# A change to a kernel

A Trainium2 kernel in raw Bass. Each change is traced through the code before it is run; then its result is given, and at the end why.

## The inputs

From the reference program:

~~~python
kernel_name = 'mk_adaln_d2_jaxref_r8_3ce3ea'
~~~

The reference program's inputs, by name, type and shape:

~~~text
L0_attn_x: float32 [16, 256, 128]
L0_attn_Wq: float32 [128, 128]
L0_attn_bq: float32 [128]
L0_attn_Wk: float32 [128, 128]
L0_attn_bk: float32 [128]
L0_attn_Wv: float32 [128, 128]
L0_attn_bv: float32 [128]
L0_attn_Wpos: float32 [128, 128]
L0_attn_Wout: float32 [128, 128]
L0_attn_bout: float32 [128]
L0_attn_u_bias: float32 [16, 8]
L0_attn_v_bias: float32 [16, 8]
L0_attn_ln_gamma: float32 [128]
L0_attn_ln_beta: float32 [128]
L0_ffn_router_w: float32 [8, 128]
L0_ffn_w_gate: float32 [8, 256, 128]
L0_ffn_w_up: float32 [8, 256, 128]
L0_ffn_w_down: float32 [8, 128, 256]
L0_c: float32 [16, 128]
L0_wmod: float32 [128, 768]
L1_attn_wq: float32 [128, 128]
L1_attn_bq: float32 [128]
L1_attn_wk: float32 [128, 128]
L1_attn_bk: float32 [128]
L1_attn_wv: float32 [128, 128]
L1_attn_bv: float32 [128]
L1_attn_wo: float32 [128, 128]
L1_attn_bo: float32 [128]
L1_ffn_w_gate: float32 [352, 128]
L1_ffn_w_up: float32 [352, 128]
L1_ffn_w_down: float32 [128, 352]
L1_c: float32 [16, 128]
L1_wmod: float32 [128, 768]
~~~

## The kernel

This version passes the check below. Parts that the changes do not touch are left out, as marked.

~~~python
from contextlib import ExitStack
import numpy as np
import concourse.bass as bass
from concourse import mybir
F32 = mybir.dt.float32
F16 = mybir.dt.float16
I32 = mybir.dt.int32
ALU = mybir.AluOpType
ACT = mybir.ActivationFunctionType
AX_X = mybir.AxisListType.X
B, T, D = 16, 256, 128
H, DH = 16, 8
N = B * T
NT = N // 128
IL = 128 // B
G, Q = 4, 4
HID, E = 256, 8
FF = 352
NPOS = 2 * T - 1
SCALE = float(DH) ** -0.5
C_EXP, C_POS, C_BD, C_ID, C_VEC, C_ROWB, C_TOT = 0, 512, 1024, 1152, 1280, 1288, 1304
R_SHIFT = 24
def shape_constants():
    c = np.zeros((128, C_TOT), np.float32)
    for g in range(G):
        for q in range(Q):
            for p in range(3):
                for d in range(DH):
                    c[(g * Q + q) * DH + d, C_EXP + g * 128 + 32 * q + DH * p + d] = 1.0
    pos = np.arange(T, dtype=np.float32)[:, None]
    div = np.exp(np.arange(0, D, 2, dtype=np.float32) * np.float32(-np.log(10000.0) / D))
    ang = (pos * div).astype(np.float32)
    near = np.stack([np.sin(ang), np.cos(ang)], -1).reshape(T, D)
    far = np.stack([np.sin(-ang), np.cos(-ang)], -1).reshape(T, D)
    c[:, C_POS:C_POS + NPOS] = np.concatenate([near[::-1], far[1:]], 0).T
    r = np.arange(128)
    c[:, C_BD:C_BD + 128] = (r[:, None] // DH == r[None, :] // DH)
    c[:, C_ID:C_ID + 128] = np.eye(128)
    c[:, C_VEC + 0] = (r % 32 // DH == 2)
    c[:, C_VEC + 1] = (r % 32 // DH == 1)
    c[:, C_VEC + 2] = (r % 32 == R_SHIFT)
    c[:, C_ROWB:C_ROWB + B] = (r[:, None] // DH == np.arange(B)[None, :])
    return c
class Chain:
    def __init__(self, eng, sem):
        self.eng, self.sem, self.n, self.base = eng, sem, 0, 0
    def __call__(self, ins):
        self.n += 1
        ins.then_inc(self.sem, 1)
# ... lines 50 to 55 stand in the diff
    def sem(name):
        return outer.enter_context(nc.semaphore(name))
    with outer:
        R1 = sb("R1", [128, N], F32, outer)
        R2M = sb("R2M", [128, (H + 1) * 2 * B * DH], F32, outer)
# ... lines 61 to 64 left out
        ROWB = sb("ROWB", [128, B], F16, outer)
# ... lines 66 to 69 left out
        LN = sb("LN", [128, 6, NT], F32, outer)
        PS = outer.enter_context(nc.psum_tensor("PS", [128, 8, 512], F32))
        banks = [PS[:, i, :] for i in range(8)]
        ST = [PS[:, 0:2, :], PS[:, 2:4, :]]
        PV = banks[6][:, 0:2 * B * (DH + 1)].rearrange("p (n e) -> p n e", e=DH + 1)
# ... lines 75 to 80 stand in the diff
        BVR = sb("BVR", [128, 128], F32, at)
        BOUT = sb("BOUT", [128, 128], F32, at)
        WVT = sb("WVT", [128, 128], F32, at)
        WOT = sb("WOT", [128, 128], F32, at)
        NW = 128 + 128 + 8
        WE = sb("WE", [128, G, NW], F32, at)
        WCUR = sb("WCUR", [128, NW], F32, at)
        PT = sb("PT", [128, G, 512], F16, at)
        QV = sb("QV", [128, N], F16, at)
        QU = sb("QU", [128, N], F16, at)
        KS = sb("KS", [128, N], F16, at)
        MH = sb("MH", [128, 2, 512], F16, at)
        P = [sb(f"P{j}", [128, N], F32, at) for j in range(2)]
        XP = [sb(f"XP{j}", [128, N], F16, at) for j in range(2)]
        XC = [sb(f"XC{j}", [128, N], F16, at) for j in range(2)]
        KC = [sb(f"KC{j}", [128, 4, T], F16, at) for j in range(2)]
        TB = [sb(f"TB{j}", [128, 512], F16, at) for j in range(2)]
        YP = sb("YP", [128, N], F16, at)
        YC = [sb(f"YC{j}", [128, N], F16, at) for j in range(2)]
        TM = sb("TM", [128, 512], F16, at)
# ... lines 101 to 107 stand in the diff
        WN = P[1][:, 512 + 12 * D:512 + 17 * D].rearrange("p (w d) -> p w d", w=5)
        HN = P[0][:, :].rearrange("p (n d) -> p n d", n=NT)
        XL = P[0][:, :].rearrange("p (n d) -> p n d", n=NT)
        at.close()
        mo = ExitStack()
        HN1 = sb("HN1", [128, NT, D], F32, mo)
        WGN = sb("WGN", [128, 16, 128], F32, mo)
        WUN = sb("WUN", [128, 16, 128], F32, mo)
        WDN = sb("WDN", [128, 16, 128], F32, mo)
# ... lines 117 to 137 left out
        QT = sb("QT", [128, N], F32, l1)
# ... lines 139 to 154 left out
        SG1 = [sb(f"SG1{j}", [128, FF], F32, ff) for j in range(2)]
        HQ = [sb(f"HQ{j}", [128, FF], F32, ff) for j in range(2)]
        XT = [sb(f"XT{j}", [128, 128], F32, ff) for j in range(2)]
        HT = [sb(f"HT{j}", [128, 3, 128], F32, ff) for j in range(2)]
        YO = [sb(f"YO{j}", [128, 128], F32, ff) for j in range(2)]
# ... lines 160 to 166 stand in the diff
        pe_prep, prep_done = sem("pe_prep"), sem("prep_done")
        h_ready, t_done, t_evac = sem("h_ready"), sem("t_done"), sem("t_evac")
        var_ready, rstd_ready = sem("var_ready"), sem("rstd_ready")
        we_ready, wcur_ready = sem("we_ready"), sem("wcur_ready")
        proj, mh_ready, stage, v_mm, v_done = (sem(s) for s in ("proj", "mh_ready", "stage", "v_mm", "v_done"))
        x_ready, zeroed = sem("x_ready"), sem("zeroed")
        y_ready = [sem(f"y_ready{p}") for p in range(2)]
        max_mm, max_done, tr_done, neg_ready, rc_ready = (sem(s) for s in (
            "max_mm", "max_done", "tr_done", "neg_ready", "rc_ready"))
        neg_in = [sem(f"neg_in{i}") for i in range(2)]
        st_mm, exp_done, pv_mm, norm_done = (sem(s) for s in ("st_mm", "exp_done", "pv_mm", "norm_done"))
        o_tr, o_ev, o_mm, o_add = (sem(s) for s in ("o_tr", "o_ev", "o_mm", "o_add"))
        ld_xl, ld_moe, ld_l1, ld_ff = (sem(s) for s in ("ld_xl", "ld_moe", "ld_l1", "ld_ff"))
        m_tr, m_ev, lg_mm, cmb = sem("m_tr"), sem("m_ev"), sem("lg_mm"), sem("cmb")
        gu_mm, sg_done, h_done, y_mm, acc_done = (sem(s) for s in ("gu_mm", "sg_done", "h_done", "y_mm", "acc_done"))
        l_q, l_ex, l_qd, l_kv, l_kvd, l_kk, l_kkd = (sem(s) for s in (
            "l_q", "l_ex", "l_qd", "l_kv", "l_kvd", "l_kk", "l_kkd"))
        l_nd, l_ndd, l_o, l_od = (sem(s) for s in ("l_nd", "l_ndd", "l_o", "l_od"))
        f_w, f_tr, f_ev, f_gu, f_sg, f_h, f_ht, f_hv, f_y, f_out = (sem(s) for s in (
            "f_w", "f_tr", "f_ev", "f_gu", "f_sg", "f_h", "f_ht", "f_hv", "f_y", "f_out"))
        f_st = [sem(f"f_st{u}") for u in range(2)]
# ... lines 188 to 193 stand in the diff
                sp.dma_start(R2[B * l:B * (l + 1), :, :], x_tok[l]).then_inc(ld_x, 16)
            sp.dma_start(CON[:, :], consts).then_inc(ld_con, 16)
            for l in range(2):
                sp.dma_start(CTR[0:16, l, :], a[f"L{l}_c"]).then_inc(ld_c, 16)
                sp.dma_start(WMOD[l], a[f"L{l}_wmod"]).then_inc(ld_c, 16)
            for i, w in enumerate(("Wq", "Wk", "Wv", "Wpos", "Wout")):
                sp.dma_start(WN[:, i, :], a["L0_attn_" + w]).then_inc(ld_w, 16)
            for i, v in enumerate(("bq", "bk", "u_bias", "v_bias", "ln_gamma", "ln_beta")):
                src = a["L0_attn_" + v]
                src = src.rearrange("(p o) -> p o", o=1) if len(src.shape) == 1 else \
                    src.rearrange("h (d o) -> (h d) o", o=1)
# ... lines 205 to 247 stand in the diff
            sp.wait_ge(norm_done, H + 1)
            for l in range(IL):
                sp.dma_start(XL[B * l:B * (l + 1), :, :], x_tok[l]).then_inc(ld_xl, 16)
            sp.wait_ge(o_add, 8)
# ... lines 252 to 257 left out
            for i, w in enumerate(("wq", "wk", "wv", "wo")):
                sp.dma_start(L1W[:, i, :], a["L1_attn_" + w]).then_inc(ld_l1, 16)
            sp.dma_start(BQ1[:, :], a["L1_attn_bq"].rearrange("(p o) -> p o", o=1)).then_inc(ld_l1, 16)
            sp.dma_start(BKV[:, 0:128], a["L1_attn_bk"].partition_broadcast(128)).then_inc(ld_l1, 16)
# ... lines 262 to 268 stand in the diff
                sp.dma_start(FN[:, at0:at0 + 256].rearrange("p (c d) -> p c d", c=2),
                             src[0:256, :].rearrange("(c p) d -> p c d", p=128)).then_inc(ld_ff, 16)
                sp.dma_start(FN[0:96, at0 + 256:at0 + 384], src[256:FF, :]).then_inc(ld_ff, 16)
            sp.dma_start(FN[:, 768:768 + FF], a["L1_ffn_w_down"]).then_inc(ld_ff, 16)
            for u in range(2):
                sp.sem_inc(f_st[u], 16 * IL)
            with sp.Fori(0, NT // 2) as m:
                for u in range(2):
                    sp.wait_ge(f_out, 2 * m + u + 3)
                    for l in range(IL):
                        sp.dma_start(out_tok[l][:, 2 * m + u, :], YO[u][B * l:B * (l + 1), :]).then_inc(f_st[u], 16)
            for u in range(2):
# ... lines 281 to 338 stand in the diff
            gp.wait_ge(acc_done, 2 + 8 * E)
            gp.memset(VN[:, :, :, 128:130], 1.0).then_inc(pool, 1)
            inverse_root(4)
            gp.wait_ge(l_od, 8)
            gp.memset(FN[:, :], 0.0).then_inc(zeroed, 1)
            inverse_root(5)
            gp.wait_ge(t_evac, 32)
            with gp.Fori(0, NT // 2) as m:
                for u in range(2):
                    n = 2 * m + u
                    gp.wait_ge(f_gu, n + 1)
                    gp.tensor_copy(XT[u][:, :], R1[:, bass.ds(128 * n, 128)]).then_inc(f_xt, 1)
        @block.scalar
        def _(act):
            A = nc.scalar.activation
            act.sem_inc(exp_done, 2)
            act.wait_ge(pe_prep, 1)
            for l in range(2):
                A(CTR[:, l, 0:16], banks[l][:, 0:16], ACT.Silu).then_inc(act_s, 1)
            act.wait_ge(ld_col, 128)
            for c in range(8):
                act.wait_ge(t_done, c + 1)
                A(R1[:, 512 * c:512 * c + 512], banks[4 + c % 2][:, :], ACT.Identity,
                  bias=COL[:, 5:6], scale=COL[:, 4:5]).then_inc(t_evac, 1)
# ... lines 363 to 397 stand in the diff
                A(w[:, 4 * (c % 4):4 * (c % 4) + 4, :], banks[c % 2][:, :].rearrange("p (w i) -> p w i", w=4),
                  ACT.Copy).then_inc(m_ev, 1)
            act.wait_ge(m_tr, 13)
            A(RT[:, :], banks[0][:, 0:E], ACT.Copy).then_inc(m_ev, 1)
            for c in range(8):
                act.wait_ge(t_done, 8 + c + 1)
                A(R1[:, 512 * c:512 * c + 512], banks[4 + c % 2][:, :], ACT.Copy).then_inc(t_evac, 1)
            act.wait_ge(gap_ready, 1)
            A(M1[2][:, :, :], M1[2][:, :, :], ACT.Exp).then_inc(cmb, 1)
            with act.Fori(0, 8) as tc:
                for k in range(16):
                    act.wait_ge(gu_mm, 16 * tc + k + 1)
                    act.wait_ge(h_done, 16 * tc + k + 1)
                    A(SG[k % 2][:, :], banks[k % 2][:, :], ACT.Silu).then_inc(sg_done, 1)
            for c in range(8):
                act.wait_ge(t_done, 16 + c + 1)
                A(R1[:, 512 * c:512 * c + 512], banks[4 + c % 2][:, :], ACT.Copy).then_inc(t_evac, 1)
            act.wait_ge(ld_l1, 128)
            for c in range(8):
# ... lines 417 to 419 left out
                A(EX[c % 2][:, :], banks[c % 2][:, :], ACT.Exp, bias=BQ1[:, 0:1]).then_inc(l_ex, 1)
            for c in range(16):
# ... lines 422 to 425 left out
                A(EX[c % 2][:, 0:256].rearrange("p (j d) -> p j d", j=2), KN[:, c, :, :], ACT.Exp).then_inc(l_ex, 1)
            for c in range(8):
                act.wait_ge(t_done, 24 + c + 1)
                A(R1[:, 512 * c:512 * c + 512], banks[4 + c % 2][:, :], ACT.Copy).then_inc(t_evac, 1)
            act.sem_inc(f_hv, 4)
            with act.Fori(0, NT // 2) as m:
                for u in range(2):
                    act.wait_ge(f_gu, 2 * m + u + 3)
                    A(SG1[u][:, :], banks[2 * u][:, 0:FF], ACT.Silu).then_inc(f_sg, 1)
                for u in range(2):
# ... lines 436 to 438 left out
                    A(HT[u][:, 0:2, :], banks[4 + u][:, 0:256].rearrange("p (c t) -> p c t", c=2), ACT.Copy).then_inc(f_hv, 1)
                    A(HT[u][0:96, 2, :], banks[4 + u][0:96, 256:384], ACT.Copy).then_inc(f_hv, 1)
        @block.tensor
        def _(pe):
            mm, tr = nc.tensor.matmul, nc.tensor.transpose
            pe.sem_inc(st_mm, 1)
# ... lines 445 to 449 left out
            pe.wait_ge(prep_done, 1)
# ... lines 451 to 455 left out
            tr(banks[6][:, 0:128], WN[:, 2, :], ident)
            tr(banks[6][:, 128:256], WN[:, 4, :], ident).then_inc(pe_prep, 1)
            pe.wait_ge(prep_done, 2)
            mm(banks[0], WN[:, 0, :], CON[:, C_EXP:C_EXP + 512], start=True, stop=True)
            mm(banks[1], WN[:, 1, :], CON[:, C_EXP:C_EXP + 512], start=True, stop=True)
            mm(banks[2], WN[:, 3, :], CON[:, C_EXP:C_EXP + 512], start=True, stop=True)
            for g in range(G):
                last = mm(banks[7][:, 3 * g:3 * g + 3], CON[:, C_EXP + 128 * g:C_EXP + 128 * g + 128],
                          VEC3[:, :], start=True, stop=True)
            last.then_inc(pe_prep, 1)
            pe.wait_ge(prep_done, 3)
            for g in range(G):
                last = mm(banks[g][:, 0:NPOS], WPE[:, 128 * g:128 * g + 128], CON[:, C_POS:C_POS + NPOS],
                          start=True, stop=True)
            last.then_inc(pe_prep, 1)
            def transposes(k, src):
                for c in range(8):
# ... lines 473 to 475 left out
                    for j in range(4):
                        last = tr(banks[4 + c % 2][:, 128 * j:128 * j + 128], src[:, 4 * c + j, :], ident)
# ... lines 478 to 480 left out
            pe.wait_ge(prep_done, 4)
            for c in range(8):
                if c >= 2:
                    pe.wait_ge(v_done, c - 1)
                for j in range(4):
                    b, jt = 2 * c + j // 2, j % 2
                    last = mm(banks[6 + c % 2][:, 128 * j:128 * j + 128],
                              R1_bi[:, b, 128 * jt:128 * jt + 128], WVT[:, :], start=True, stop=True)
# ... lines 489 to 549 stand in the diff
            def context(h, jt, part, parts, src=None):
                if part == 0 and src is None:
                    pe.wait_ge(exp_done, 8 * h + 4 * (jt + 1) + 2)
                    if jt == 0:
                        pe.wait_ge(norm_done, h + 1)
                src = P[jt] if src is None else src
                todo = list(range(2 * B))[32 * part // parts:32 * (part + 1) // parts]
                for n in todo:
                    it, b = n // B, n % B
                    last = mm(PV[:, n, :], src[:, b * T + it * 128:b * T + it * 128 + 128],
                              V[:, b, jt, h + 1, :], start=(jt == 0 and n == 0), stop=(jt == 1),
                              skip_group_check=True)
# ... lines 562 to 570 stand in the diff
                    h = g * Q + q
                    if q == 3 and not last:
# ... lines 573 to 594 stand in the diff
            context(H - 1, 1, 0, 1)
            pe.wait_ge(norm_done, H + 1)
            for c in range(8):
                if c >= 2:
                    pe.wait_ge(o_ev, c - 1)
                for j in range(4):
                    n = (c // 4) * B + 4 * (c % 4) + j
                    last = tr(banks[c % 2][:, 128 * j:128 * j + 128], CTX[:, n, 1:, :], ident)
                last.then_inc(o_tr, 1)
            pe.wait_ge(o_ev, 8)
            for c in range(8):
                if c >= 2:
                    pe.wait_ge(o_add, c - 1)
                for j in range(4):
                    n = 4 * c + j
                    last = mm(banks[2 + c % 2][:, 128 * j:128 * j + 128], R1[:, 128 * n:128 * n + 128], WOT[:, :],
# ... lines 611 to 613 left out
            for c in range(12):
                if c >= 2:
                    pe.wait_ge(m_ev, c - 1)
                src = (WGN, WUN, WDN)[c // 4]
                for j in range(4):
                    last = tr(banks[c % 2][:, 128 * j:128 * j + 128], src[:, 4 * (c % 4) + j, :], ident)
                last.then_inc(m_tr, 1)
            pe.wait_ge(m_ev, 11)
            tr(banks[0][:, 0:E], RN[:, :], ident[0:E, 0:E]).then_inc(m_tr, 1)
# ... lines 623 to 625 left out
            for n in range(NT):
                last = mm(banks[6][:, E * n:E * n + E], R1[:, 128 * n:128 * n + 128], RT[:, :], start=True, stop=True)
            last.then_inc(lg_mm, 1)
            def experts_up(tc, k):
# ... lines 630 to 632 left out
                mm(banks[2 + k % 2], WUT[:, k, :], x, start=True, stop=True).then_inc(gu_mm, 1)
# ... lines 634 to 653 left out
            for c in range(8):
                if c >= 2:
                    pe.wait_ge(l_qd, c - 1)
                mm(banks[c % 2], L1W[:, 0, :], R1[:, 512 * c:512 * c + 512], start=True, stop=True).then_inc(l_q, 1)
# ... lines 658 to 733 left out
        def _(ve):
            TT, TS, STT = nc.vector.tensor_tensor, nc.vector.tensor_scalar, nc.vector.scalar_tensor_tensor
# ... lines 736 to 740 left out
            def normalise(k, src, dst, ready, scale=None, shift=None):
# ... lines 742 to 751 left out
                STT(LN[:, 1, :], LN[:, 1, :], 1.0 / D, LN[:, 4, :], ALU.mult, ALU.add).then_inc(var_ready, 1)
# ... lines 753 to 757 left out
                if scale is not None:
                    step(last)
                    for c in range(8):
                        t = dst[:, 4 * c:4 * c + 4, :]
                        step(TT(t, t, scale.unsqueeze(1).to_broadcast([128, 4, D]), ALU.mult))
                        TT(t, t, shift.unsqueeze(1).to_broadcast([128, 4, D]), ALU.add).then_inc(ready, 1)
# ... lines 764 to 767 left out
            last.then_inc(prep_done, 1)
# ... lines 769 to 784 left out
            nc.vector.tensor_copy(VEC3[:, 2:3], COL[:, 1:2]).then_inc(prep_done, 1)
# ... lines 786 to 789 left out
            nc.vector.tensor_copy(ROWB[:, :], CON[:, C_ROWB:C_ROWB + B])
            TS(WE[:, :, 0:128], banks[0].rearrange("p (g c) -> p g c", g=G), SCALE, None, ALU.mult)
            nc.vector.tensor_copy(WE[:, :, 128:256], banks[1].rearrange("p (g c) -> p g c", g=G))
            step(nc.vector.tensor_copy(WPE, banks[2]))
            step(nc.vector.tensor_copy(WE[:, :, 256:259], banks[7][:, 0:12].rearrange("p (g c) -> p g c", g=G)))
            step(TS(WE[:, :, 258:259], WE[:, :, 258:259], vec[:, 2:3], None, ALU.add))
            for kind in range(3):
                m = 1 if kind == 2 else 0
                TS(WE[:, :, 259 + kind:260 + kind], WE[:, :, 256 + kind:257 + kind], vec[:, m:m + 1], None, ALU.mult)
            nc.vector.tensor_copy(WE[:, :, 262:264], vec[:, 0:2].unsqueeze(1).to_broadcast([128, G, 2])).then_inc(we_ready, 1)
            nc.vector.memset(V[:, :, :, 0, :], 1.0)
            nc.vector.memset(V[:, :, :, 1:, DH:DH + 1], 1.0).then_inc(prep_done, 1)
            ve.wait_ge(pe_prep, 5)
            for g in range(G):
                step(TS(MH[:, g % 2, 0:NPOS], banks[g][:, 0:NPOS], vec[:, 1:2], None, ALU.mult))
                last = TT(PT[:, g, 0:NPOS], banks[g][:, 0:NPOS], MH[:, g % 2, 0:NPOS], ALU.subtract)
                step(last)
            nc.vector.memset(P[1][:, :], 1.0).then_inc(prep_done, 1)
# ... lines 808 to 811 left out
            for c in range(8):
                ve.wait_ge(v_mm, c + 1)
                TT(V[:, 2 * c:2 * c + 2, :, 1:, 0:DH],
                   banks[6 + c % 2].rearrange("p (b j h e) -> p b j h e", b=2, j=2, e=DH),
                   BVR[:, :].rearrange("p (h e) -> p h e", e=DH).unsqueeze(1).unsqueeze(1).to_broadcast([128, 2, 2, H, DH]),
                   ALU.add).then_inc(v_done, 1)
            ve.wait_ge(prep_done, 4)
            ve.wait_ge(v_done, 8)
# ... lines 820 to 885 stand in the diff
            normalise_context(H - 1)
            def add_projection(c, bank, bias, gate, x, done):
                t4 = bank.rearrange("p (n d) -> p n d", n=4)
                s = TMP[:, :].rearrange("p (n d) -> p n d", n=4)
                if c:
                    ve.wait_ge(done, c)
                step(TT(s, t4, bias.unsqueeze(1).to_broadcast([128, 4, D]), ALU.add))
                step(TT(s, s, gate.unsqueeze(1).to_broadcast([128, 4, D]), ALU.mult))
                TT(R2[:, 4 * c:4 * c + 4, :], s, x[:, 4 * c:4 * c + 4, :], ALU.add).then_inc(done, 1)
# ... lines 895 to 905 left out
            def best(src, onehot, top, rank):
                step(nc.vector.tensor_reduce(top[:, :, 0], src[:, :, :], AX_X, ALU.max))
                step(TT(onehot[:, :, :], src[:, :, :], top[:, :, :].to_broadcast(wide), ALU.is_ge))
                step(TT(LG[2][:, :, :], onehot[:, :, :], RANK[:, :, :], ALU.mult))
                step(nc.vector.tensor_reduce(rank[:, :, 0], LG[2][:, :, :], AX_X, ALU.max))
                step(TT(onehot[:, :, :], LG[2][:, :, :], rank[:, :, :].to_broadcast(wide), ALU.is_equal))
            best(LG[0], LG[1], M1[0], M1[1])
            step(STT(LG[0][:, :, :], LG[1][:, :, :], -3.0e38, LG[0][:, :, :], ALU.mult, ALU.add))
            best(LG[0], LG[3], M1[2], M1[3])
            TT(M1[2][:, :, :], M1[2][:, :, :], M1[0][:, :, :], ALU.subtract).then_inc(gap_ready, 1)
            ve.wait_ge(cmb, 1)
            step(TS(M1[4][:, :, :], M1[2][:, :, :], 1.0, None, ALU.add))
# ... lines 918 to 932 left out
            with ve.Fori(0, 8) as tc:
                nc.vector.tensor_copy(CMBT[:, :, :], CMB[:, bass.ds(4 * tc, 4), :]).then_inc(cmbt, 1)
                ve.wait_ge(cmbt, 3 * tc + 1)
                for e in range(E):
                    for k in (2 * e, 2 * e + 1):
# ... lines 938 to 940 left out
                        TT(HB[k % 4][:, :], SG[k % 2][:, :], banks[2 + k % 2], ALU.mult).then_inc(h_done, 1)
# ... lines 942 to 945 left out
                TT(ACC2[:, :, :], ACC[:, :, :], MOD[0][:, 5, :].unsqueeze(1).to_broadcast([128, 4, D]), ALU.mult).then_inc(cmbt, 1)
                ve.wait_ge(cmbt, 3 * tc + 2)
                x4 = R2[:, bass.ds(4 * tc, 4), :]
                TT(x4, x4, ACC2[:, :, :], ALU.add).then_inc(cmbt, 1)
# ... lines 950 to 952 left out
            def feature_map(dst, e, r, done):
                STT(dst, e, 1.0, r, ALU.min, ALU.add).then_inc(done, 1)
# ... lines 955 to 958 left out
            def keys_values(b):
                ve.wait_ge(l_kv, b + 1)
                kv = banks[2 + b % 2].rearrange("p (j s d) -> p j s d", j=2, s=2)
                for s, dst in enumerate((KN[:, b, :, :], VN[:, b, :, 0:128])):
                    TT(dst, kv[:, :, s, :], BKV[:, 128 * s:128 * s + 128].unsqueeze(1).to_broadcast([128, 2, 128]),
                       ALU.add).then_inc(l_kvd, 1)
# ... lines 965 to 976 left out
            for b in range(B):
                ve.wait_ge(l_kkm, b + 1)
                TT(KVM[:, b, :], banks[4 + b % 2][:, 0:128], blockdiag, ALU.mult).then_inc(l_kkd, 1)
                TS(KSM[:, b, :], blockdiag, banks[4 + b % 2][:, 128:129], None, ALU.mult).then_inc(l_kkd, 1)
            for c in range(8):
# ... lines 982 to 986 left out
                TT(R1_bi[:, 2 * c:2 * c + 2, :], banks[c % 2].rearrange("p (b i) -> p b i", b=2),
                   ZR[:, :].rearrange("p (b i) -> p b i", b=2), ALU.mult).then_inc(l_ndd, 1)
# ... lines 989 to 1024 left out
            with ve.Fori(0, NT // 2) as m:
# ... lines 1026 to 1028 left out
                for u in range(2):
# ... lines 1030 to 1032 left out
                    TT(HQ[u][:, :], SG1[u][:, :], banks[2 * u + 1][:, 0:FF], ALU.mult).then_inc(f_h, 1)
# ... lines 1034 to 1037 left out
                for u in range(2):
# ... lines 1039 to 1042 left out
                    TT(YO[u][:, :], QS[2][:, 128 * u:128 * u + 128], R2[:, n, :], ALU.add).then_inc(f_out, 1)
# ... lines 1044 to 1062 left out
~~~

## The check

Each version is built for the chip and then run in the instruction-level simulator with its race detector on. The run must end, and the outputs must be finite and agree with the reference within bounds. A version can fail by a data race, a semaphore race, a deadlock, NaN or inf, wrong values, a read of memory that it has not written, or a refusal by the build. The simulator fills memory that was never written with NaN and refuses most reads of bytes that still belong to an earlier tile.

## Change 1, to the kernel above

~~~diff
--- before.py
+++ after.py
@@ -50,6 +50,8 @@
         self.eng.wait_ge(self.sem, self.base + self.n)
 def adaln_program(nc, a, out):
     consts = nc.inline_tensor(shape_constants(), name="shape_constants").ap()
+    keys_d = nc.dram_tensor("keys_high", [Q, DH, N], F16, kind="Internal").ap()
+    pos_d = nc.dram_tensor("positions_split", [128, G, 512], F16, kind="Internal").ap()
     outer = ExitStack()
     def sb(name, shape, dt, ctx):
         return ctx.enter_context(nc.sbuf_tensor(name, shape, dt))
@@ -75,6 +77,7 @@
         ident = CON[:, C_ID:C_ID + 128]
         blockdiag = CON[:, C_BD:C_BD + 128]
         R1_bi = R1[:, :].rearrange("p (i b) -> p b i", b=B)
+        R1_bsa = R1[:, :].rearrange("p (a s b) -> p b s a", s=8, b=B)
         at = ExitStack()
         COL = sb("COL", [128, 8], F32, at)
         CTR = sb("CTR", [128, 2, 128], F32, at)
@@ -101,7 +104,7 @@
         KM = [sb(f"KM{j}", [128, T], F16, at) for j in range(2)]
         V = sb("V", [128, B, 2, H + 1, DH + 1], F32, at)
         MX = [sb(f"MX{j}", [128, 32], F32, at) for j in range(2)]
-        NEG = [sb(f"NEG{j}", [16, 128], F16, at) for j in range(2)]
+        NEG = [sb(f"NEG{j}", [128, 16], F16, at) for j in range(2)]
         RC = sb("RC", [128, 2 * B], F32, at)
         WPE = P[1][:, 0:512]
         WMOD = [P[1][:, 512 + 6 * D * l:512 + 6 * D * (l + 1)] for l in range(2)]
@@ -160,7 +163,7 @@
         ff.close()
         ld_x, ld_con, ld_w, ld_c, ld_col = (sem(s) for s in ("ld_x", "ld_con", "ld_w", "ld_c", "ld_col"))
         dve, pool, act_s, pe_s = sem("dve_step"), sem("pool_step"), sem("act_step"), sem("pe_step")
-        yc_masked = sem("yc_masked")
+        keys_out, pos_out, xc_ready = sem("keys_out"), sem("pos_out"), sem("xc_ready")
         cmbt, loop_dve = sem("cmbt"), sem("loop_dve")
         loop_per = [0]
         pre_ready, gap_ready, l_kkm, f_xt, f_q = (sem(s) for s in ("pre_ready", "gap_ready", "l_kkm", "f_xt", "f_q"))
@@ -188,6 +191,9 @@
         block = outer.enter_context(nc.Block())
         x_tok = a["L0_attn_x"].rearrange("b (n l) d -> l b n d", l=IL)
         out_tok = out.rearrange("b (n l) d -> l b n d", l=IL)
+        def projection(c):
+            kind, chunk = (c % 2, c // 2) if c < 16 else (2, c - 8)
+            return kind, chunk, banks[4 + chunk % 2]
         @block.sync
         def _(sp):
             for l in range(IL):
@@ -205,43 +211,42 @@
                 sp.dma_start(COL[:, i:i + 1], src).then_inc(ld_col, 16)
             for dst, v in ((BVR, "bv"), (BOUT, "bout")):
                 sp.dma_start(dst[:, :], a["L0_attn_" + v].partition_broadcast(128)).then_inc(ld_col, 16)
-            yp_dst = YP[:, :].rearrange("p (a s b) -> p s a b", s=8, b=B)
-            qv_src = QV[:, :].rearrange("p (a s b) -> p s a b", s=8, b=B)
-            def operands_for_maximum(h, g, q, head_group):
-                lo, src = 64 * (q % 2), 32 * q
+            def keys_to_dram(g):
+                sp.wait_ge(stage, 24 * (g + 1))
+                for q in range(Q):
+                    sp.dma_start(keys_d[q], KS[32 * q:32 * q + DH, :]).then_inc(keys_out, 16)
+            def operands_for_maximum(g, q):
+                p, src, done = q % 2, slice(32 * q, 32 * q + 8), y_ready[q % 2]
                 for s in range(8):
-                    rows = slice(lo + 8 * s, lo + 8 * s + 8)
-                    sp.dma_start(yp_dst[rows, s], qv_src[src:src + 8, s]).then_inc(y_ready[q % 2], 16)
-                    sp.dma_start(TM[rows, 0:504], PT[src:src + 8, head_group, 7 - s:511 - s]).then_inc(y_ready[q % 2], 16)
+                    rows = slice(64 * p + 8 * (7 - s), 64 * p + 8 * (7 - s) + 8)
+                    sp.dma_start(YP[rows, :].rearrange("p (b s a) -> p s b a", b=B, s=8)[:, s],
+                                 QV[src, :].rearrange("p (b s a) -> p s b a", b=B, s=8)[:, s]).then_inc(done, 16)
+                pos = pos_d[src, g, :]
+                window = bass.AP(pos.tensor, pos.offset, [[1, 8], [G * 512, DH], [1, 504]])
+                sp.dma_start(TM[64 * p:64 * p + 64, 0:504], window).then_inc(done, 16)
                 for b in range(B):
-                    rows = slice(8 * b, 8 * b + 8)
-                    sp.dma_start(YC[q % 2][rows, :], QU[src:src + 8, :]).then_inc(y_ready[q % 2], 16)
-                    sp.dma_start(KM[q % 2][rows, :], KS[src:src + 8, b * T:(b + 1) * T]).then_inc(y_ready[q % 2], 16)
-            def shift_rows(n, q, half):
-                sp.wait_ge(neg_ready, 2 * n + half + 1)
-                row = XC[q % 2][R_SHIFT:R_SHIFT + 1, half * 2048:(half + 1) * 2048]
-                sp.dma_start(row.rearrange("p (a m) -> p a m", a=16), NEG[half][:, :]).then_inc(neg_in[half], 16)
-            sp.wait_ge(zeroed, 6)
-            sp.wait_ge(stage, 24)
-            for q in range(2):
-                operands_for_maximum(q, 0, q, 0)
-            shift_rows(0, 0, 0)
-            shift_rows(0, 0, 1)
+                    cols = slice(b * T, b * T + T)
+                    sp.dma_start(YC[p][8 * b:8 * b + 8, cols], QU[src, cols]).then_inc(done, 16)
+                sp.wait_ge(keys_out, 64 * (g + 1))
+                sp.dma_start(KM[p][:, :], keys_d[q].rearrange("d (b j) -> b d j", b=B)).then_inc(done, 16)
+            sp.wait_ge(prep_done, 4)
+            sp.dma_start(pos_d[:, :, 0:NPOS], PT[:, :, 0:NPOS]).then_inc(pos_out, 16)
+            sp.wait_ge(pos_out, 16)
+            sp.wait_ge(zeroed, 8)
+            keys_to_dram(0)
+            operands_for_maximum(0, 0)
+            operands_for_maximum(0, 1)
             def group(g, last):
                 for q in range(Q):
                     h = g * Q + q
                     if q < 2:
                         sp.wait_ge(max_mm, 16 * (h + 1))
-                        operands_for_maximum(h + 2, g, q + 2, g)
+                        operands_for_maximum(g, q + 2)
                     elif q == 3 and not last:
                         sp.wait_ge(max_mm, 16 * (h + 1))
-                        sp.wait_ge(stage, 24 * (g + 2))
-                        operands_for_maximum(h + 1, g, 0, g + 1)
-                        operands_for_maximum(h + 2, g, 1, g + 1)
-                    if q < 3 or not last:
-                        sp.wait_ge(st_mm, 8 * h + 1)
-                        shift_rows(h + 1, (q + 1) % 4, 0)
-                        shift_rows(h + 1, (q + 1) % 4, 1)
+                        keys_to_dram(g + 1)
+                        operands_for_maximum(g + 1, 0)
+                        operands_for_maximum(g + 1, 1)
             with sp.Fori(0, G - 1) as g:
                 group(g, False)
             group(G - 1, True)
@@ -262,7 +267,7 @@
             sp.dma_start(BKV[:, 128:256], a["L1_attn_bv"].partition_broadcast(128)).then_inc(ld_l1, 16)
             sp.dma_start(BO1[:, :], a["L1_attn_bo"].partition_broadcast(128)).then_inc(ld_l1, 16)
             sp.wait_ge(l_od, 8)
-            sp.wait_ge(zeroed, 7)
+            sp.wait_ge(zeroed, 9)
             for k, w in enumerate(("gate", "up")):
                 src = a["L1_ffn_w_" + w]
                 at0 = 384 * k
@@ -281,58 +286,26 @@
                 sp.wait_ge(f_st[u], 16 * IL * (NT // 2 + 1))
         @block.gpsimd
         def _(gp):
-            for i, t in enumerate((XP[0], XP[1], XC[0], XC[1], YP)):
+            for t in (XP[0], XP[1], XC[0], XC[1], YP, YC[0], YC[1]):
                 gp.memset(t[:, :], 0.0).then_inc(zeroed, 1)
             gp.memset(LN[:, 5, :], -0.5).then_inc(zeroed, 1)
             def inverse_root(n):
                 gp.wait_ge(var_ready, n)
                 if n == 1:
-                    gp.wait_ge(zeroed, 6)
+                    gp.wait_ge(zeroed, 8)
                 gp.tensor_tensor(LN[:, 2, :], LN[:, 1, :], LN[:, 5, :], ALU.pow).then_inc(rstd_ready, 1)
             inverse_root(1)
             inverse_root(2)
             def current_weights(g):
                 gp.tensor_copy(WCUR[:, :], WE[:, g, :]).then_inc(wcur_ready, 1)
                 gp.wait_ge(wcur_ready, g + 1)
-            qv4 = QV[:, :].rearrange("p (a s b) -> p s a b", s=4, b=B)
-            xp4 = [x[:, :].rearrange("p (a s b) -> p s a b", s=4, b=B) for x in XP]
-            qu4 = QU[:, :].rearrange("p (i c w) -> p w i c", c=4, w=4)
-            xc4 = [x[:, :].rearrange("p (i c w) -> p w i c", c=4, w=4) for x in XC]
-            ks4 = KS[:, :].rearrange("p (c w j) -> p w c j", c=4, w=4)
-            def operands_for_scores(n, q, g):
-                p, src = q % 2, slice(32 * q, 32 * q + 32)
-                few = slice(32 * q, 32 * q + R_SHIFT)
-                for w in range(4):
-                    to = slice(32 * w, 32 * w + 32)
-                    to_few = slice(32 * w, 32 * w + R_SHIFT)
-                    gp.tensor_copy(TB[p][to, 0:508], PT[src, g, 3 - w:511 - w]).then_inc(x_ready, 1)
-                    gp.drain()
-                    gp.tensor_copy(KC[p][to, :, :], ks4[src, w]).then_inc(x_ready, 1)
-                    gp.drain()
-                    gp.tensor_copy(xp4[p][to_few, w], qv4[few, w]).then_inc(x_ready, 1)
-                    gp.drain()
-                    gp.tensor_copy(xc4[p][to_few, w], qu4[few, w]).then_inc(x_ready, 1)
-                    gp.drain()
             gp.wait_ge(we_ready, 1)
             current_weights(0)
             gp.wait_ge(stage, 24)
             current_weights(1)
-            operands_for_scores(0, 0, 0)
-            operands_for_scores(1, 1, 0)
-            def group(g, last):
-                for q in range(Q):
-                    h = g * Q + q
-                    if q >= 2 and last:
-                        continue
-                    if q == 2:
-                        gp.wait_ge(stage, 24 * (g + 2))
-                    gp.wait_ge(st_mm, 8 * (h + 1) + 1)
-                    operands_for_scores(h + 2, (q + 2) % 4, g if q < 2 else g + 1)
-            with gp.Fori(0, G - 2) as g:
-                group(g, False)
-                current_weights(g + 2)
-            group(G - 2, False)
-            group(G - 1, True)
+            for g in range(2, G):
+                gp.wait_ge(stage, 24 * g)
+                current_weights(g)
             inverse_root(3)
             for e in range(E):
                 gp.memset(RANK[:, :, e], float(E - e)).then_inc(pool, 1)
@@ -363,35 +336,56 @@
             def masked_high(g):
                 act.wait_ge(wcur_ready, g + 1)
                 for c in range(24):
-                    kind = c // 8
-                    act.wait_ge(proj, 24 * g + c + 1)
+                    kind, chunk, bank = projection(c)
+                    act.wait_ge(proj, 16 * g + chunk + 1)
                     if c >= 2:
                         act.wait_ge(stage, 24 * g + c - 1)
-                    A(MH[:, c % 2, :], banks[4 + c % 2][:, :], ACT.Identity,
+                    A(MH[:, c % 2, :], bank, ACT.Identity,
                       bias=WCUR[:, 259 + kind:260 + kind],
                       scale=WCUR[:, 262 + (kind == 2):263 + (kind == 2)]).then_inc(mh_ready, 1)
+            def content_queries(q, w):
+                A(XC[q % 2][32 * w:32 * w + R_SHIFT, :].rearrange("p (c w k) -> p w c k", c=4, w=4)[:, w],
+                  QU[32 * q:32 * q + R_SHIFT, :].rearrange("p (c w k) -> p w c k", c=4, w=4)[:, w],
+                  ACT.Copy).then_inc(xc_ready, 1)
+            def shift_rows(n, q, half):
+                act.wait_ge(neg_ready, 2 * n + half + 1)
+                row = XC[q % 2][R_SHIFT:R_SHIFT + 1, :].rearrange("p (m h a) -> p h m a", h=2, a=16)
+                act.dma_start(row[:, half], NEG[half][:, :]).then_inc(neg_in[half], 16)
             masked_high(0)
-            def exponentials(h):
+            act.wait_ge(stage, 24)
+            act.wait_ge(zeroed, 8)
+            for w in range(4):
+                content_queries(0, w)
+            shift_rows(0, 0, 0)
+            shift_rows(0, 0, 1)
+            def exponentials(h, q, copies):
                 for jt in range(2):
                     for up in range(4):
-                        u = 8 * h + 4 * jt + up
-                        act.wait_ge(st_mm, u + 2)
+                        u = 4 * jt + up
+                        act.wait_ge(st_mm, 8 * h + u + 2)
                         if up == 0:
                             act.wait_ge(pv_mm, 2 * h + jt + 1)
-                        dst = P[jt][:, :].rearrange("p (b i) -> p i b", b=B)[:, 64 * up:64 * up + 64, :]
-                        A(dst, ST[up % 2].rearrange("p k (i b) -> p (k i) b", b=B), ACT.Exp).then_inc(exp_done, 1)
+                        dst = P[jt][:, :].rearrange("p (m a) -> p a m", a=32)[:, 8 * up:8 * up + 8, :]
+                        A(dst, ST[up % 2].rearrange("p k (a m) -> p (k a) m", m=128), ACT.Exp).then_inc(exp_done, 1)
+                        if copies and u in (0, 1, 2, 3):
+                            content_queries((q + 1) % 4, u)
+                        if copies and u >= 6:
+                            shift_rows(h + 1, (q + 1) % 4, u - 6)
             def group(g, last):
                 for q in range(Q):
                     if q == 3 and not last:
                         masked_high(g + 1)
-                    exponentials(g * Q + q)
+                        act.wait_ge(stage, 24 * (g + 2))
+                    exponentials(g * Q + q, q, q < 3 or not last)
             with act.Fori(0, G - 1) as g:
                 group(g, False)
             group(G - 1, True)
             for c in range(8):
                 act.wait_ge(o_tr, c + 1)
-                dst = R1[:, :].rearrange("p (i c w) -> p c w i", c=4, w=4)[:, c % 4, :, 128 * (c // 4):128 * (c // 4) + 128]
-                A(dst, banks[c % 2][:, :].rearrange("p (w i) -> p w i", w=4), ACT.Copy).then_inc(o_ev, 1)
+                for s in range(4):
+                    dst = R1[:, :].rearrange("p (a s c w) -> p s c w a", s=8, c=4, w=4)[:, 4 * (c // 4) + s, c % 4]
+                    ev = A(dst, banks[c % 2][:, :].rearrange("p (w s a) -> p s w a", w=4, s=4)[:, s], ACT.Copy)
+                ev.then_inc(o_ev, 1)
             for c in range(12):
                 act.wait_ge(m_tr, c + 1)
                 w = (WGT, WUT, WDT)[c // 4]
@@ -489,61 +483,57 @@
                 last.then_inc(v_mm, 1)
             def project(g):
                 pe.wait_ge(wcur_ready, g + 1)
-                for c in range(24):
-                    kind, cc = c // 8, c % 8
-                    if not (isinstance(g, int) and g == 0 and c < 2):
-                        if c < 2:
-                            pe.wait_ge(max_done, 64 * g)
-                        else:
-                            pe.wait_ge(stage, 24 * g + c - 1)
-                    rhs = R1[:, 512 * cc:512 * cc + 512] if kind < 2 else R1_bi[:, 2 * cc:2 * cc + 2, :]
-                    mm(banks[4 + c % 2], WCUR[:, 128 * (kind == 2):128 * (kind == 2) + 128], rhs,
+                for c in range(16):
+                    keys, cc = c // 8, c % 8
+                    if c >= 2:
+                        pe.wait_ge(stage, 24 * g + (2 * c - 2 if c <= 9 else c + 7))
+                    elif not (isinstance(g, int) and g == 0):
+                        pe.wait_ge(max_done, 64 * g)
+                    rhs = R1_bi[:, 2 * cc:2 * cc + 2, :] if keys else R1_bsa[:, 2 * cc:2 * cc + 2]
+                    mm(banks[4 + c % 2], WCUR[:, 128 * keys:128 * keys + 128], rhs,
                        start=True, stop=True).then_inc(proj, 1)
             project(0)
             pe.wait_ge(v_done, 9)
-            def maximum_scores(n, q, kk):
+            def maximum_scores(n, pair, q, kk):
+                p = q % 2
                 if kk == 0:
-                    pe.wait_ge(yc_masked, n + 1)
+                    pe.wait_ge(y_ready[p], 416 * pair)
                 if isinstance(n, int) and n == 0:
                     if kk >= 2:
                         pe.wait_ge(max_done, kk - 1)
                 elif not (q == 0 and kk < 2):
                     pe.wait_ge(max_done, 16 * n + kk - 1)
-                p = q % 2
                 rows = slice(64 * p, 64 * p + 64)
+                yp = YP[rows, :].rearrange("p (m a) -> p a m", a=32)
+                yc = YC[p][:, :].rearrange("p (m a) -> p a m", a=32)
                 for half in range(2):
                     a8 = 2 * kk + half
                     o = banks[4 + kk % 2][:, 256 * half:256 * half + 256]
-                    mm(o, YP[rows, 128 * a8:128 * a8 + 128], TM[rows, 248 - 8 * a8:504 - 8 * a8],
-                       start=True, stop=False, skip_group_check=True)
-                    last = mm(o, YC[p][:, 128 * a8:128 * a8 + 128], KM[p][:, :],
-                              start=False, stop=True, skip_group_check=True)
+                    mm(o, yp[:, a8], TM[rows, 248 - 8 * a8:504 - 8 * a8], start=True, stop=False, skip_group_check=True)
+                    last = mm(o, yc[:, a8], KM[p][:, :], start=False, stop=True, skip_group_check=True)
                 last.then_inc(max_mm, 1)
-            def turn_maxima(n, q, half):
-                pe.wait_ge(max_done, 16 * n + 8 * half + 8)
-                if not (isinstance(n, int) and n == 0 and half == 0):
-                    pe.wait_ge(neg_ready, 2 * n + half)
-                tr(banks[7][0:16, 0:128], MX[q % 2][:, 16 * half:16 * half + 16], ident).then_inc(tr_done, 1)
             def scores(h, q, k):
                 jt, ib, p = k // 8, k % 8, q % 2
                 if k == 0:
-                    pe.wait_ge(x_ready, 16 * (h + 1))
+                    pe.wait_ge(x_ready, 12 * (h + 1))
+                    pe.wait_ge(xc_ready, 4 * (h + 1))
                     pe.wait_ge(neg_in[0], 16 * (h + 1))
                 if k == 4:
                     pe.wait_ge(neg_in[1], 16 * (h + 1))
                 if k % 2 == 0:
                     pe.wait_ge(exp_done, 8 * h + k // 2 + 1)
-                bank = ST[(k // 2) % 2][:, k % 2, :]
+                o = ST[(k // 2) % 2][:, k % 2, :].rearrange("p (a m) -> p a m", a=4)
+                xp = XP[p][:, :].rearrange("p (b r s a) -> p r a b s", b=B, r=2, s=4)
                 for j in range(8):
                     a4 = 8 * ib + j
                     y0 = 252 - 4 * a4 + 128 * jt
-                    mm(bank[:, 64 * j:64 * j + 64], TB[p][:, y0:y0 + 128], XP[p][:, 64 * a4:64 * a4 + 64],
+                    mm(o[:, j // 2].rearrange("p (b r s) -> p r b s", r=2, s=4)[:, j % 2],
+                       TB[p][:, y0:y0 + 128], xp[:, j % 2, a4 // 2],
                        start=(j == 0), stop=False, skip_group_check=True)
-                o = bank.rearrange("p (i b) -> p i b", b=B)
-                xc = XC[p][:, :].rearrange("p (i b) -> p i b", b=B)
+                xc = XC[p][:, :].rearrange("p (m a) -> p a m", a=32)
                 for c in range(4):
-                    last = mm(o[:, :, 4 * c:4 * c + 4], KC[p][:, c, 128 * jt:128 * jt + 128],
-                              xc[:, 32 * ib:32 * ib + 32, 4 * c:4 * c + 4],
+                    last = mm(o[:, :, 32 * c:32 * c + 32], KC[p][:, c, 128 * jt:128 * jt + 128],
+                              xc[:, 4 * ib:4 * ib + 4, 32 * c:32 * c + 32],
                               start=False, stop=(c == 3), skip_group_check=True)
                 if k % 2:
                     last.then_inc(st_mm, 1)
@@ -562,9 +552,7 @@
                 if part == parts - 1:
                     last.then_inc(pv_mm, 1)
             for kk in range(16):
-                maximum_scores(0, 0, kk)
-            turn_maxima(0, 0, 0)
-            turn_maxima(0, 0, 1)
+                maximum_scores(0, 1, 0, kk)
             context(-1, 0, 0, 1, src=P[1])
             def group(g, last):
                 for q in range(Q):
@@ -573,22 +561,15 @@
                         project(g + 1)
                     for k in range(16):
                         if q < 3:
-                            maximum_scores(h + 1, q + 1, k)
+                            maximum_scores(h + 1, 2 * g + (q + 1) // 2 + 1, q + 1, k)
                         scores(h, q, k)
-                        if q < 3 and k == 9:
-                            turn_maxima(h + 1, q + 1, 0)
                         if k < 8:
                             context(h - 1, 1, k, 8)
                         elif k >= 9:
                             context(h, 0, k - 9, 7)
-                    if q < 3:
-                        turn_maxima(h + 1, q + 1, 1)
-                    elif not last:
-                        pe.wait_ge(stage, 24 * (g + 2))
-                        for k in range(16):
-                            maximum_scores(h + 1, 0, k)
-                        turn_maxima(h + 1, 0, 0)
-                        turn_maxima(h + 1, 0, 1)
+                        if q == 3 and not last and k >= 8:
+                            for kk in (2 * k - 16, 2 * k - 15):
+                                maximum_scores(h + 1, 2 * g + 3, 0, kk)
             with pe.Fori(0, G - 1) as g:
                 group(g, False)
             group(G - 1, True)
@@ -820,66 +801,79 @@
             ve.sem_inc(v_done, 1)
             def split_rows(g):
                 if not (isinstance(g, int) and g == 0):
-                    ve.wait_ge(x_ready, 64 * g)
+                    ve.wait_ge(x_ready, 48 * g)
+                    ve.wait_ge(xc_ready, 16 * g)
+                    ve.wait_ge(keys_out, 64 * g)
                     for p in range(2):
-                        ve.wait_ge(y_ready[p], 768 * 2 * g)
+                        ve.wait_ge(y_ready[p], 416 * 2 * g)
                 for c in range(24):
-                    kind, cc = c // 8, c % 8
+                    kind, chunk, bank = projection(c)
+                    cols = slice(512 * (chunk % 8), 512 * (chunk % 8) + 512)
                     ve.wait_ge(mh_ready, 24 * g + c + 1)
-                    STT((QV, QU, KS)[kind][:, 512 * cc:512 * cc + 512], banks[4 + c % 2],
+                    STT((QV, QU, KS)[kind][:, cols], bank,
                         WCUR[:, 256 + kind:257 + kind], MH[:, c % 2, :], ALU.add, ALU.subtract).then_inc(stage, 1)
             split_rows(0)
             def maximum(n, q, kk):
+                if kk == 0 and not (isinstance(n, int) and n < 2):
+                    ve.wait_ge(neg_ready, 2 * n - 2)
                 ve.wait_ge(max_mm, 16 * n + kk + 1)
                 nc.vector.tensor_reduce(MX[q % 2][:, 2 * kk:2 * kk + 2],
                                         banks[4 + kk % 2].rearrange("p (a j) -> p a j", a=2), AX_X, ALU.max)\
                     .then_inc(max_done, 1)
-            def negate(n, half):
-                ve.wait_ge(tr_done, 2 * n + half + 1)
+            def negate(n, q, half):
+                ve.wait_ge(max_done, 16 * n + 8 * half + 8)
                 if not (isinstance(n, int) and n == 0):
                     ve.wait_ge(neg_in[half], 16 * n)
-                TS(NEG[half][:, :], banks[7][0:16, 0:128], -1.0, None, ALU.mult).then_inc(neg_ready, 1)
+                TS(NEG[half][:, :], MX[q % 2][:, 16 * half:16 * half + 16], -1.0, None, ALU.mult).then_inc(neg_ready, 1)
+            def operand(g, q, c):
+                p, w, kind = q % 2, c // 3, c % 3
+                to, src = slice(32 * w, 32 * w + 32), slice(32 * q, 32 * q + 32)
+                if kind == 0:
+                    cp = nc.vector.tensor_copy(TB[p][to, 0:508], PT[src, g, 3 - w:511 - w])
+                elif kind == 1:
+                    cp = nc.vector.tensor_copy(KC[p][to, :, :],
+                                               KS[src, :].rearrange("p (c w j) -> p w c j", c=4, w=4)[:, w])
+                else:
+                    cp = nc.vector.tensor_copy(
+                        XP[p][32 * w:32 * w + R_SHIFT, :].rearrange("p (m s a) -> p s m a", s=4, a=32)[:, w],
+                        QV[32 * q:32 * q + R_SHIFT, :].rearrange("p (m s a) -> p s m a", s=4, a=32)[:, w])
+                cp.then_inc(x_ready, 1)
             def normalise_context(h):
                 ve.wait_ge(pv_mm, 2 * h + 4)
                 nc.vector.reciprocal(RC[:, :], PV[:, :, DH]).then_inc(rc_ready, 1)
                 ve.wait_ge(rc_ready, h + 2)
                 TT(CTX[:, :, h + 1, :], PV[:, :, 0:DH], RC[:, :].unsqueeze(2).to_broadcast([128, 2 * B, DH]),
                    ALU.mult).then_inc(norm_done, 1)
-            def mask_queries(pair, q):
-                ve.wait_ge(y_ready[q % 2], 768 * pair)
-                y = YC[q % 2][:, :].rearrange("p (i b) -> p i b", b=B)
-                TT(y, y, ROWB[:, :].unsqueeze(1).to_broadcast([128, T, B]), ALU.mult).then_inc(yc_masked, 1)
-            mask_queries(1, 0)
-            mask_queries(1, 1)
+            for c in range(12):
+                ve.wait_ge(stage, 24)
+                operand(0, 0, c)
             for kk in range(16):
                 maximum(0, 0, kk)
-            negate(0, 0)
-            negate(0, 1)
+            negate(0, 0, 0)
+            negate(0, 0, 1)
             def group(g, last):
                 for q in range(Q):
                     h = g * Q + q
-                    if q < 3:
-                        for k in range(8):
-                            maximum(h + 1, q + 1, k)
+                    if q == 3:
+                        if not last:
+                            split_rows(g + 1)
                         normalise_context(h - 1)
-                        for k in range(8, 16):
-                            maximum(h + 1, q + 1, k)
-                            if k == 9:
-                                negate(h + 1, 0)
-                            if k == 12 and q < 2:
-                                mask_queries(2 * g + 2, q + 2)
-                        negate(h + 1, 1)
-                    elif not last:
-                        split_rows(g + 1)
-                        normalise_context(h - 1)
-                        mask_queries(2 * g + 3, 0)
-                        mask_queries(2 * g + 3, 1)
-                        for k in range(16):
-                            maximum(h + 1, 0, k)
-                        negate(h + 1, 0)
-                        negate(h + 1, 1)
-                    else:
-                        normalise_context(h - 1)
+                        if last:
+                            continue
+                    ve.wait_ge(st_mm, 8 * h + 1)
+                    ve.wait_ge(stage, 24 * (g + (q == 3) + 1))
+                    if q == 3:
+                        for c in range(12):
+                            operand(g + 1, 0, c)
+                    for k in range(16):
+                        maximum(h + 1, (q + 1) % 4, k)
+                        if q < 3 and k < 12:
+                            operand(g, q + 1, k)
+                        if q < 3 and k == 7:
+                            normalise_context(h - 1)
+                        if k == 9:
+                            negate(h + 1, q + 1, 0)
+                    negate(h + 1, q + 1, 1)
             with ve.Fori(0, G - 1) as g:
                 group(g, False)
             group(G - 1, True)
~~~

### Trace

1. Hunks in order.
- DRAM scratch `keys_d` [4,8,4096] and `pos_d` [128,4,512], F16.
- View `R1_bsa`, columns (b s a), token i = 8a+s. `NEG` becomes [128,16].
- `yc_masked` goes; `keys_out`, `pos_out`, `xc_ready` come. `projection(c)` maps 24 stages to 16 chunks in banks 4/5.
- sync: new operand DMAs, `zeroed` 8 and 9.
- gpsimd: memsets of `YC`; score copies removed.
- scalar: `masked_high`, `content_queries`, `shift_rows`, `exponentials`, the output copy.
- tensor: `project`, `maximum_scores`, `scores`; `turn_maxima` removed.
- vector: `split_rows`, `negate`, `operand`, a new group body.

2. Projection counts. Chunk c reuses the bank of c-2. For c=2 the wait is `2*c-2` = 2, which is both stages of chunk 0. For c=9 it is 16, after chunk 7. For c=10 it is 17, chunk 8 (stage index 16). For c=15 it is 22, chunk 13. `proj` rises by 16 per group and ACT waits `16*g+chunk+1`. Kinds 0 and 1 both use `WCUR[:,0:128]` and the same query columns, so sharing one product is right. `MH` reuse waits for `c-1` stages. The counts agree.

3. Does sharing a bank let ACT and DVE meet there? Stage 0 fires `mh_ready`, and DVE runs `STT(... bank ...)` on bank 4. ACT's c=1 has no `stage` wait and reads bank 4 too. Formerly c=1 was on bank 5, and c=2 waited for stage 0. So two reads of one bank may now overlap. They touch no byte in conflict. The Trainium skill's PSUM page says that on silicon read against read also collides. Whether the check's detector counts two reads is not shown. The L1 query section has ACT reading `banks[c % 2]`, but its DVE side is left out. This stays the open risk.

4. Maximum layout. `yp[:, a8]` has m=(b,s) on its columns. YP rows 8(7-s)+d carry QV for s. The window `[[1,8],[G*512,DH],[1,504]]` puts pos[d, r+x] in TM row 8r+d. With r=7-s and x=248-8a+j the index is 255-(8a+s)+j, as wanted. The top read is 7+503=510, inside NPOS=511. TM reads end at column 504. KM row 8b+d is key d of batch b. YC holds only its own b block, the rest zero from the new memsets, so `mask_queries` is not needed. `sp.wait_ge(zeroed, 8)`: seven memsets plus LN, which matches.

5. `y_ready` per operand set: 8+1+16+1 = 26 DMAs, 416. Pair for head n: q=0 gives 2g+1, q=2 gives 2g+2, next q=0 gives 2g+3. `split_rows(g)` waits 832g, both pairs of the earlier group. A new set is issued only after `max_mm` 16(h+1), which follows PE's wait for the old set, so increments of two sets do not mix. `keys_out` is 4·16 = 64 per group.

6. DRAM hazards. `pos_d` is written after `prep_done` 4 and waited by `pos_out` 16; only columns 0..510 are read. `keys_d` is read after `keys_out` 64(g+1). Its rewrite waits `stage` 24(g+2); DVE reaches that only after `y_ready` 832(g+1), so the old KM loads have landed. The source shapes [8,8,504] and [16,8,256] differ from the destination's rank, but counts and order match; the passing NEG copy also pairs [1,16,128] with [16,128].

7. Scores layout. XP column (b r s a), i = 8a+4r+s, a4 = 2a+r. `xp[:, j % 2, a4 // 2]` gives 64 columns (b,s); the output slice `o[:, j//2]...[:, j%2]` names the same ones. TB row block w gives 255-4a4-w+j. `y0+128` tops at 508, the copied width. The four XC matmuls use b=4c+w in both KC and XC, 128 columns each. `exponentials` merges (k a) with strides 512 and 128, four a's per bank, and writes a = 8up..8up+7. Consistent.

8. Shift row. NEG[m,a] goes to column 32m+16·half+a. `scores` k=0..3 reads a below 16 and waits `neg_in[0]`; k=4 waits `neg_in[1]`, before a=16. In the second jt both are long done. The two halves interleave in 32-byte pieces but share no byte. `content_queries` writes rows below 24 of each quadrant, so row 24 belongs to the DMA alone. XC's zeroing is covered by `act.wait_ge(zeroed, 8)`.

9. Buffer reuse. DVE `operand` for h+1 overwrites what head h-1 read and follows `st_mm` 8h+1, with initial 1: all 8h pairs done. ACT's copy follows `st_mm` 8h+2. `x_ready` is 12 per head, 48 per group; `xc_ready` 4 and 16. MX reuse waits `neg_ready` 2n-2, both halves of n-2. `negate` waits `max_done` 16n+8 or 16n+16, and `neg_in` 16n. XP's memset precedes DVE's write because `inverse_root(1)` waits `zeroed` 8 before releasing `rstd_ready`.

10. The removed PE wait on `stage` at q=3: can `maximum_scores(h+1,...,0,0)` overwrite a bank still read by the split? It waits `y_ready[0]` 416(2g+3), whose DMAs SP issues after `stage` 24(g+2). Ordered.

11. Cycle at q=3, h=3. PE projects after `max_done` 64; ACT finishes head 2 and masks; DVE splits once `xc_ready` is 16 (4 initial, 12 from heads 0 to 2). PE then runs k=0..7 of scores, using exps 0 and 1, and context(2,1). DVE normalises head 2, copies, and takes maxima. PE issues kk 0..9 at k=8..12. ACT's `shift_rows` after u=6 needs `negate` at kk=9, already possible; PE's k=14 needs only exp u=5. Half 1 follows k=15. For q<3, PE's k=9 context needs `norm_done`, which DVE gives after maximum 7. No cycle. At the end DVE's `continue` skips maxima that PE also does not issue.

12. Last pieces. WCUR for g=2,3 waits `stage` 48, 72, after its previous users. P columns are (b s a), so CTX rows are 32s'+a, token 8a+4it+s'. The output copy writes `(a s c w)` with s=4·it+s', restoring R1's (i b) order. Four ACT copies share one increment on the last; the Trainium skill's PSUM page calls the ScalarE queue strict FIFO. Engine operands stay in SBUF/PSUM where legal; 64-column and 128-column outputs fit one bank.

13. Weighing: layouts, counts, reuse and progress all close. The riskiest new byte access is `maximum_scores` into banks 4/5 at q=3, closed by `pe.wait_ge(y_ready[p], 416 * pair)`. What remains is the read-with-read bank overlap of step 3, a B if the detector counts it. The more likely forecast is a pass.

Verdict before the run: it passes the check (chance of passing: 66 in 100).

### Result

The version failed with a data race.

~~~text
PsumBankConflict: PSUM bank conflict (core 0): DVE READ(PS) and the earlier Activation READ(PS) both use PSUM bank 4, partitions 0-31, and nothing orders them: the earlier instruction is Activation instruction #12 and engine DVE is only synchronized with Activation instructions through #11.
Prior Instruction I-595 : ACT Activation wait:S[proj]>=1 out=[dt.float16@MH_set+512:[[1024, 128], [1, 512]]] in=[dt.float32@PS_set+2048:[[4096, 128], [1, 512]], dt.float32@WCUR_set+260:[[264, 128], [1, 1]], dt.float32@WCUR_set+262:[[264, 128], [1, 1]], 0] func=ActivationFunctionType.Identity  update:S[mh_ready]++1
Current Instruction I-6679 : DVE TensorScalarPtr wait:S[mh_ready]>=1 out=[dt.float16@QV_set:[[4096, 128], [1, 512]]] in=[dt.float32@PS_set+2048:[[4096, 128], [1, 512]], dt.float32@WCUR_set+256:[[264, 128], [1, 1]], dt.float16@MH_set:[[1024, 128], [1, 512]]] op0=AluOpType.add reverse0=False op1=AluOpType.subtract reverse1=False apply_transpose=False is_tensor_scalar_addr=False is_scalar_tensor_tensor=True is_tensor_tensor_scan=False negate_second_output=False  update:S[stage]++1
~~~

## Trying a fix

Step 3 found this. Activation #12 (I-595, `proj`>=1) is the c=1 read of bank 4 into `MH`+512; I-6679 is DVE's stage 0, `mh_ready`>=1. ACT must wait for the preceding `stage` whenever one chunk serves two kinds: odd c below 16.

~~~diff
--- before.py
+++ after.py
@@ -339,5 +339,7 @@
                     kind, chunk, bank = projection(c)
                     act.wait_ge(proj, 16 * g + chunk + 1)
-                    if c >= 2:
+                    if c % 2 and c < 16:
+                        act.wait_ge(stage, 24 * g + c)
+                    elif c >= 2:
                         act.wait_ge(stage, 24 * g + c - 1)
                     A(MH[:, c % 2, :], bank, ACT.Identity,
~~~

With odd c below 16, ACT reads the shared bank only after DVE's stage c-1; DVE's stage c already follows ACT through `mh_ready`. Neighbouring chunks use different banks. Stage c-1 needs only an earlier `mh_ready` and waits that do not depend on this ACT read, so no cycle appears. The `MH` reuse bound is kept. A second fault in the new layouts or DMAs, hidden by this early stop, is the main risk. Chance of passing: 77 in 100.

The patched version passed the check.

The run confirms that the added `stage` waits order every shared-bank read, and that no second fault stood behind the first in this check; the patched version was not run on a chip. The patch cures the fault and keeps the sixteen projections per group, of which the eight query chunks each serve two stages. It gives up the overlap of ACT's odd-c read below 16 with DVE's preceding stage on that bank, which was the conflict itself. The printed code shows no other place to mend.

## Why change 1 failed

The deciding rule is in the message: a bank and its partitions count as one place, for two reads as well. The Trainium skill's PSUM page agrees: ScalarE and VectorE reads on one bank and quadrant collided on 20 of 20 executes, mostly with wrong data. On silicon the values read could be wrong wherever the two reads overlap in time.

In the earlier kernel c=1 read bank 5, and ACT's return to bank 4 at c=2 waited for `stage` 1.

The trace in hindsight. Step 3 found the exact pair and named the missing `stage` wait, then left it open with "They touch no byte in conflict" and "Whether the check's detector counts two reads is not shown". Bytes are not the unit of the rule. The same step cited the Trainium skill's PSUM page, on which read against read also collides. Discounting the unordered pair rested on an unchecked assumption about the detector.

Step 3 stopped at c=1. Running c=3 gives `stage` 2 for ACT against `mh_ready` 3 for DVE's c=2, again unordered: eight exposed pairs per group.

Step 13 says that layouts, counts, reuse and progress all close, then calls a pass more likely with this bank overlap still open. Step 2's counts are right, but "sharing one product is right" covers only the values. The removed one-stage-per-bank alternation had kept the two readers apart.

To carry over. When a change lets two stages share one PSUM bank, check that each ScalarE access and each VectorE access to the same 32-partition quadrant of that bank are ordered against each other, even when both only read. Run the first two stages of the pair with the semaphore values.
